# A change to a kernel

A Trainium2 kernel in Tile. Each change is traced through the code before it is run; then its result is given, and at the end why.

## The inputs

From the reference program:

~~~python
kernel_name = 'mk_gnn_resnorm_d2_gnn_r8_4ca959'
~~~

The reference program's inputs, by name, type and shape:

~~~text
x: float32 [1250, 512]
src: int32 [40000]
dst: int32 [40000]
edge_attr_64: float32 [40000, 64]
L0_gnn_ln1_g: float32 [512]
L0_gnn_ln1_b: float32 [512]
L0_gnn_Wl: float32 [512, 512]
L0_gnn_Wr: float32 [512, 512]
L0_gnn_att: float32 [8, 64]
L0_gnn_gat_bias: float32 [512]
L0_gnn_ln2_g: float32 [512]
L0_gnn_ln2_b: float32 [512]
L0_gnn_W1: float32 [512, 2048]
L0_gnn_b1: float32 [2048]
L0_gnn_W2: float32 [2048, 512]
L0_gnn_b2: float32 [512]
L1_gnn_W_e: float32 [64, 512]
L1_gnn_b_e: float32 [512]
L1_gnn_W1: float32 [512, 1024]
L1_gnn_b1: float32 [1024]
L1_gnn_g1: float32 [1024]
L1_gnn_beta1: float32 [1024]
L1_gnn_W2: float32 [1024, 512]
L1_gnn_b2: float32 [512]
L1_gnn_g2: float32 [512]
L1_gnn_beta2: float32 [512]
L1_gnn_eps: float32 []
~~~

## The kernel

This version passes the check below. Parts that the changes do not touch are left out, as marked.

~~~python
from contextlib import ExitStack
import concourse.bass as bass
import concourse.tile as tile
from concourse import mybir
from concourse._compat import with_exitstack
F32 = mybir.dt.float32
BF16 = mybir.dt.bfloat16
I32 = mybir.dt.int32
AF = mybir.ActivationFunctionType
OP = mybir.AluOpType
AX = mybir.AxisListType
PSUM = bass.MemoryType.PSUM
DRAM = bass.MemoryType.DRAM
P = 128
N = 1250
D = 512
HEADS = 8
CH = D // HEADS
# ... lines 19 to 21 left out
KD = D // P
NB = 10
PN = [128] * 9 + [98]
EP, ET = 125, 320
# ... lines 26 to 31 left out
TW = D + 2 * HEADS
BIG = 1e30
LN_EPS = 1e-5
NCH = [(0, 512), (512, 512), (1024, 226)]
@with_exitstack
def general_path(ctx, tc, x, src, dst, edge_attr, ln1_g, ln1_b, Wl, Wr, att, gat_bias,
# ... lines 38 to 65 left out
    const = ctx.enter_context(tc.tile_pool(name="const", bufs=1))
# ... lines 67 to 69 left out
    def row(ap, n, name, pool=const):
# ... lines 71 to 75 left out
    ident = const.tile([P, P], F32, name="ident")
    nc.vector.tensor_scalar(ident, jp, 0.0, None, op0=OP.is_equal)
# ... lines 78 to 87 left out
    ln_eps = const.tile([P, 1], F32, name="ln_eps")
# ... lines 89 to 93 left out
    first = const.tile([P, 3], F32, name="first")
# ... lines 95 to 102 left out
    cols = const.tile([P, 52], F32, name="cols")
    with tc.tile_pool(name="colsp", bufs=1) as cp, tc.tile_pool(name="colsq", bufs=1, space=PSUM) as cq:
        rows = cp.tile([52, P], F32, name="rows")
        at = 0
# ... lines 107 to 109 left out
        pt = cq.tile([P, 52], F32, name="pt")
# ... lines 111 to 119 left out
        nc.scalar.activation(rs, var, AF.Sqrt, bias=ln_eps)
        nc.vector.reciprocal(rs, rs)
    with tc.tile_pool(name="fillp", bufs=1) as fp:
# ... lines 123 to 134 left out
    with ExitStack() as s1:
        wp = s1.enter_context(tc.tile_pool(name="wp", bufs=1))
        np_ = s1.enter_context(tc.tile_pool(name="np", bufs=2))
        nq = s1.enter_context(tc.tile_pool(name="nq", bufs=1, space=PSUM))
# ... lines 139 to 143 left out
        sp = s1.enter_context(tc.tile_pool(name="sp", bufs=1))
        sw = s1.enter_context(tc.tile_pool(name="sw", bufs=1))
        sq = s1.enter_context(tc.tile_pool(name="sq", bufs=2, space=PSUM))
# ... lines 147 to 181 left out
        for t0 in range(0, ET, TG):
# ... lines 183 to 188 left out
            for t1 in range(t0, t0 + TG, 4):
                pr = sq.tile([EP, 4, P], F32, name="pr")
# ... lines 191 to 194 left out
                    same = sw.tile([EP, EP], BF16, name="same")
# ... lines 196 to 219 left out
        rs = np_.tile([P, NB], F32, name="rs", bufs=1)
        inverse_std(rs, mv[:, :, 1])
        for b in range(NB):
# ... lines 223 to 228 left out
            pt = nq.tile([P, KD, P], F32, name="pt1")
            for k in range(KD):
                nc.tensor.transpose(pt[:, k, :pn], h[:pn, k * P:(k + 1) * P], ident[:pn, :pn])
            hT = np_.tile([P, KD, P], F32, name="hT")
            nc.scalar.copy(hT[:, :, :pn], pt[:, :, :pn])
            for w, table in ((wl, xl_t), (wr, xr_t)):
                pm = nq.tile([P, D], F32, name="pm")
# ... lines 236 to 245 left out
    G = 8
    rec_read = None
    att_puts = []
    with ExitStack() as s2:
        ip = s2.enter_context(tc.tile_pool(name="ip", bufs=2))
        ep = s2.enter_context(tc.tile_pool(name="ep", bufs=2))
        eq = s2.enter_context(tc.tile_pool(name="eq", bufs=2, space=PSUM))
# ... lines 253 to 274 left out
        def same_dst(pool, psum, t0, n):
# ... lines 276 to 278 left out
            S = pool.tile([P, 4, P], F32, name="S")
# ... lines 280 to 282 left out
        for g0 in range(0, NT, G):
# ... lines 284 to 287 left out
            for q0 in range(0, g, 4):
# ... lines 289 to 294 left out
                xv = xr[:, :n, :]
# ... lines 296 to 318 left out
            pm = eq.tile([P, G * HEADS], F32, name="pm2", tag="ptr")
# ... lines 320 to 324 left out
            for q0 in range(0, g, 4):
                n = min(4, g - q0)
                t0 = g0 + q0
                S = same_dst(ep, eq, t0, n)
                xv = xl[:, q0:q0 + n, :].rearrange("p t (h c) -> p (t h) c", c=CH)
# ... lines 330 to 333 left out
                for j in range(n):
                    ps = eq.tile([P, D], F32, name="pnum", bufs=3)
# ... lines 336 to 359 left out
    with ExitStack() as s3:
        mp = s3.enter_context(tc.tile_pool(name="mp", bufs=1))
        mw = s3.enter_context(tc.tile_pool(name="mw", bufs=3))
        mq = s3.enter_context(tc.tile_pool(name="mq", bufs=2, space=PSUM))
        part = mp.tile([P, 3, TW + 1], F32, name="part")
# ... lines 365 to 454 left out
    with ExitStack() as s3:
        mp = s3.enter_context(tc.tile_pool(name="mp2", bufs=1))
        mw = s3.enter_context(tc.tile_pool(name="mw2", bufs=3))
        hp = s3.enter_context(tc.tile_pool(name="hp", bufs=2))
        hq = s3.enter_context(tc.tile_pool(name="hq", bufs=2, space=PSUM))
        rs = mp.tile([P, NB], F32, name="rs3")
# ... lines 461 to 463 left out
        for n0, nn in NCH:
            hT = hp.tile([P, KD, 512], F32, name="hT3", bufs=1)
# ... lines 466 to 484 left out
            for b in blocks:
                pn = PN[b]
                o = b * P - n0
                py = hq.tile([P, D], F32, name="py")
# ... lines 489 to 491 left out
                xv = x_sb[:pn, b, :]
# ... lines 493 to 498 left out
        for b in range(NB):
            pn = PN[b]
            xv = x_sb[:pn, b, :]
# ... lines 502 to 506 left out
    vp = ctx.enter_context(tc.tile_pool(name="vp", bufs=1))
# ... lines 508 to 512 left out
    with ExitStack() as s4:
        fp = s4.enter_context(tc.tile_pool(name="fp", bufs=3))
        fq = s4.enter_context(tc.tile_pool(name="fq", bufs=2, space=PSUM))
# ... lines 516 to 518 left out
        for t0 in range(0, NT, 4):
# ... lines 520 to 532 left out
            S = same_dst(fp, fq, t0, n)
# ... lines 534 to 540 left out
            for j in range(n):
                ps = fq.tile([P, D], F32, name="ps5")
# ... lines 543 to 551 left out
    with ExitStack() as s5:
        lp = s5.enter_context(tc.tile_pool(name="lp", bufs=1))
        lw = s5.enter_context(tc.tile_pool(name="lw", bufs=3))
        lq = s5.enter_context(tc.tile_pool(name="lq", bufs=2, space=PSUM))
        own = owners(lp)
        part = lp.tile([P, 3, D], F32, name="part5")
        for c, m in TC:
            nc.sync.dma_start(part[:m, c, :], aggc_t[c * P:c * P + m, :])
        hT = lp.tile([P, KD, N], F32, name="hT5")
# ... lines 561 to 603 left out
        for b in range(NB):
# ... lines 605 to 608 left out
            xv = x_sb[:pn, b, :]
            nc.vector.tensor_add(xv, xv, pt[:pn])
            row_stats(lw, mv, b, xv)
        rs = lp.tile([P, NB], F32, name="rs6")
# ... lines 613 to 619 left out
KB = [44, 40, 37, 35, 33, 32, 31, 29, 27, 25]
KO = [sum(KB[:b]) for b in range(NB)]
# ... lines 622 to 625 left out
CX = CH + 1
LEFT, RIGHT = 20, 44
MID = RIGHT - LEFT
XW = HEADS * CX
CN, GB = 5, 7
GN = 20
ORDER = range(NB - 1, -1, -1)
NEG = 1e38
# ... lines 634 to 638 left out
def gnn_kernel(ctx, tc, x, src, dst, edge_attr, ln1_g, ln1_b, Wl, Wr, att, gat_bias,
# ... lines 640 to 647 left out
    def scatter(table, idx, rows, bound, group):
        s = nc.gpsimd.indirect_dma_start(
            out=table, out_offset=bass.IndirectOffsetOnAxis(ap=idx, axis=0),
            in_=rows, in_offset=None, bounds_check=bound, oob_is_err=False)
        tc.declare_no_dep(s.ins, group=group, reason="rows are unique")
        tc.add_to_no_dep_group(group, s.ins)
        return s
    def gather(rows, table, idx):
        return nc.gpsimd.indirect_dma_start(
            out=rows, out_offset=None, in_=table,
# ... lines 658 to 662 left out
    const = ctx.enter_context(tc.tile_pool(name="const", bufs=1))
    def row(ap, n, name, pool=const):
        t = pool.tile([P, n], F32, name=name)
        nc.sync.dma_start(t, bass.AP(tensor=ap.tensor, offset=ap.offset, ap=[[0, P], [1, n]]))
        return t
    jp = const.tile([P, P], I32, name="jp")
    nc.gpsimd.iota(jp, pattern=[[1, P]], base=0, channel_multiplier=-1)
# ... lines 670 to 677 stand in the diff
            def __getattr__(self, name):
                def call(*args, **kw):
                    ins = getattr(engine, name)(*args, **kw)
                    if latest:
                        tc.add_manual_dep(ins.ins, latest["ins"].ins.name, no_sync, reason="order of the program")
# ... lines 683 to 692 left out
    cols = const.tile([P, 72], F32, name="cols")
# ... lines 694 to 696 left out
    order = const.tile([P, KD, P], F32, name="order")
    wr = const.tile([P, KD, D], F32, name="wr")
    nxr9 = const.tile([P, HEADS, CX], F32, name="nxr9")
    ncols = const.tile([P, 2 * KD], F32, name="ncols")
    src_v = src.rearrange("(e o) -> e o", o=1)
    def to_src(engine, s_f, s_n, b):
        ks = slice(KO[b], KO[b] + KB[b])
# ... lines 704 to 706 left out
    with ExitStack() as s0:
        kl = s0.enter_context(tc.tile_pool(name="kl", bufs=1))
        hT = kl.tile([P, KD, N], F32, name="hT")
        wl = kl.tile([P, KD, D], F32, name="wl")
        hn = kl.tile([P, NB, D], F32, name="hn")
        q_b = kl.tile([P, D], F32, name="q_b")
        so = kl.tile([P, NB, 4], F32, name="so")
        bad = kl.tile([P, 3], F32, name="bad")
        s_n = kl.tile([P, KB[NB - 1]], I32, name="s_n")
        s_f = kl.tile([P, KB[NB - 1]], F32, name="s_f")
        xn = kl.tile([P, D], F32, name="xn")
        xT = kl.tile([P, KD, P], F32, name="xT")
        rT = kl.tile([P, KD, P], F32, name="rT")
        ones = kl.tile([P, P], F32, name="ones")
        xs = [kl.tile([P, HEADS, CX], F32, name=f"xo{b}") for b in range(NB)]
        t = kl.tile([P, HEADS, CH], F32, name="t")
        kp = s0.enter_context(tc.tile_pool(name="kp", bufs=1))
        kq = s0.enter_context(tc.tile_pool(name="kq", bufs=1, space=PSUM))
        lq = s0.enter_context(tc.tile_pool(name="lq", bufs=2, space=PSUM))
        V, A, T = (inorder(e) for e in (nc.vector, nc.scalar, nc.tensor))
# ... lines 727 to 736 left out
        rows = kp.tile([72, P], F32, name="rows")
        at = 0
# ... lines 739 to 753 left out
        V.tensor_scalar(ident, jp, 0.0, None, op0=OP.is_equal)
        V.memset(ones, 1.0)
        V.memset(ln_eps, LN_EPS)
        same = kp.tile([P, 2, P], F32, name="same")
# ... lines 758 to 774 left out
        held = kp.tile([P, 1], F32, name="held")
        V.tensor_scalar(held, free, -1.0, 1.0, op0=OP.mult, op1=OP.add)
        past = kp.tile([P, 1], F32, name="past")
        V.tensor_scalar(past, free, float(KB[0]), None, op0=OP.mult)
# ... lines 779 to 781 left out
        V.tensor_scalar(f_d, ident[:EP, :EP], f_f, None, op0=OP.mult)
        pa = kq.tile([P, KD], F32, name="pa", tag="pka")
        T.transpose(pa, att_r, ident[:KD, :KD])
# ... lines 785 to 789 left out
        V.tensor_scalar(pos, ac, 0.0, None, op0=OP.is_gt)
# ... lines 791 to 799 left out
        line = kp.tile([P, NB], I32, name="line")
# ... lines 801 to 807 left out
        V.tensor_scalar(back_, back_, low_, None, op0=OP.add)
# ... lines 809 to 811 left out
        V.tensor_scalar(flip, rk, float(RIGHT), -2.0, op0=OP.is_ge, op1=OP.mult)
        V.tensor_scalar(sg, pos, 2.0, -1.0, op0=OP.mult, op1=OP.add)
        V.scalar_tensor_tensor(q, flip, 1.0, sg, op0=OP.add, op1=OP.mult)
        V.scalar_tensor_tensor(val, ac, 0.8, q, op0=OP.mult, op1=OP.mult)
        V.tensor_mul(ac, ac, sg)
# ... lines 817 to 823 stand in the diff
        ordering(0, val)
        rs = kp.tile([P, 2, NB], F32, name="rs")
        w_t = kp.tile([P, KD, D], F32, name="w_t")
        def stats(*blocks):
            for b in blocks:
# ... lines 829 to 831 left out
        def root(b0, b1_):
            A.activation(rs[:, 0, b0:b1_], mv[:, b0:b1_, 1], AF.Sqrt, bias=ln_eps)
        def spread(b0, b1_):
            V.reciprocal(rs[:, 0, b0:b1_], rs[:, 0, b0:b1_])
            V.scalar_tensor_tensor(rs[:, 1, b0:b1_], mv[:, b0:b1_, 0], -1.0, rs[:, 0, b0:b1_], op0=OP.mult, op1=OP.mult)
        def normed(engine, *blocks):
            for b in blocks:
                pn = PN[b]
                if engine is V:
                    V.tensor_scalar(hn[:pn, b, :], x_sb[:pn, b, :], mv[:pn, b, 0:1], rs[:pn, 0, b:b + 1],
                                    op0=OP.subtract, op1=OP.mult)
                else:
                    A.activation(hn[:pn, b, :], x_sb[:pn, b, :], AF.Identity,
                                 scale=rs[:pn, 0, b:b + 1], bias=rs[:pn, 1, b:b + 1])
                nc.sync.dma_start(hn_t[b * P:b * P + pn, :], hn[:pn, b, :])
        def turned(n0, nn):
            for k in range(KD):
                pt = lq.tile([P, 512], F32, name="pt1")
                for b in range(n0 // P, (n0 + nn + P - 1) // P):
                    pn = PN[b]
                    T.transpose(pt[:, b * P - n0:b * P - n0 + pn], hn[:pn, b, k * P:(k + 1) * P], ident[:pn, :pn])
                A.activation(hT[:, k, n0:n0 + nn], pt[:, :nn], AF.Identity,
                             scale=cols[:, 52 + k:53 + k], bias=cols[:, 56 + k:57 + k])
        pms = {}
        def product(b):
            pms[b] = pm = lq.tile([P, D], F32, name="pm")
            for k in range(KD):
                T.matmul(pm[:PN[b]], hT[:, k, b * P:b * P + PN[b]], wl[:, k, :], start=(k == 0), stop=(k == KD - 1))
        def taken(b):
            A.copy(xs[b][:PN[b], :, 1:], pms.pop(b)[:PN[b]].rearrange("p (h c) -> p h c", c=CH))
        def lin(*blocks):
            for b in blocks:
                o, pn = xs[b], PN[b]
                V.scalar_tensor_tensor(t[:pn], o[:pn, :, 1:], 0.25, q_b[:pn].rearrange("p (h c) -> p h c", c=CH),
                                       op0=OP.mult, op1=OP.mult)
                V.tensor_reduce(o[:pn, :, 0:1], t[:pn], axis=AX.X, op=OP.add)
                nc.sync.dma_start(xl_t[b * P:b * P + pn, :], o[:pn].rearrange("p h c -> p (h c)"))
# ... lines 869 to 873 left out
            pt = lq.tile([P, KD, P], F32, name="pt1")
# ... lines 875 to 878 left out
        for r in range(KD):
            pm = lq.tile([P, KD, P], F32, name="pm")
# ... lines 881 to 886 left out
        V.scalar_tensor_tensor(t4, all_, float(LEFT), t4, op0=OP.is_lt, op1=OP.add)
        V.scalar_tensor_tensor(t4, all_, float(RIGHT), t4, op0=OP.is_gt, op1=OP.add)
        V.scalar_tensor_tensor(t4, ac, 1e12, t4, op0=OP.is_gt, op1=OP.add)
# ... lines 890 to 894 left out
        pt = kq.tile([P, 72], F32, name="pt", tag="s")
# ... lines 896 to 938 left out
        V.tensor_tensor(d_f, d_i, d2_i, op=OP.is_gt)
# ... lines 940 to 998 left out
        first = kp.tile([P, NB], F32, name="first")
        V.tensor_scalar(first, kb, -1.0, float(E), op0=OP.mult, op1=OP.add)
        zero = kp.tile([1, HEADS, CX], F32, name="zero")
# ... lines 1002 to 1004 left out
        lin(4, 5)
        full = kp.tile([P, NB], F32, name="full")
        sl = so[:, NB - 1, :]
        V.scalar_tensor_tensor(sl[:, 0:1], sl[:, 0:1], held, past, op0=OP.mult, op1=OP.add)
        V.tensor_add(sl[:, 0:1], sl[:, 0:1], sv[:, 0:1])
        V.tensor_tensor(first, first, so[:, :, 0], op=OP.min)
        V.tensor_copy(w_i, first)
        gather(s_n, src_v, w_i[:, NB - 1:NB])
        V.tensor_copy(v_i, so[:, :, 2])
        V.scalar_tensor_tensor(sl[:, 2:3], sl[:, 2:3], held, sv[:, 2:3], op0=OP.mult, op1=OP.add)
        V.tensor_scalar(v_c, so[:, :, 2], float(N - 1), None, op0=OP.min)
        gather(xn, hn_t, v_c[:, NB - 1:NB])
# ... lines 1017 to 1021 left out
        product(7)
        taken(7)
        lin(6)
        skip = kp.tile([P, NB], F32, name="skip")
        V.tensor_sub(skip, so[:, :, 0], first)
        sh = kp.tile([P, NB, KB[0]], F32, name="sh")
        in_ = kp.tile([P, NB, KB[0]], F32, name="in_")
        shape = [P, NB, KB[0]]
        V.tensor_tensor(sh, kk[:, None, :].to_broadcast(shape), skip[:, :, None].to_broadcast(shape), op=OP.subtract)
        V.tensor_tensor(in_, sh, so[:, :, 1:2].to_broadcast(shape), op=OP.is_lt)
        V.scalar_tensor_tensor(ok, sh, 0.0, in_, op0=OP.is_ge, op1=OP.mult)
        lin(7)
        product(8)
        pb = kq.tile([1, 3], F32, name="pb", tag="s")
        T.matmul(pb, ones[:, 0:1], bad, start=True, stop=True)
        to_src(V, s_f, s_n, NB - 1)
        bad1 = kp.tile([1, 1], F32, name="bad1")
# ... lines 1039 to 1044 stand in the diff
        A.copy(sgn, q_b.rearrange("p (h c) -> p h c", c=CH)[:, :, LEFT:RIGHT])
        A.copy(undo, pu_)
        pg = kq.tile([P, KD], F32, name="pg", tag="s")
# ... lines 1048 to 1073 stand in the diff
            fdram = sa.enter_context(tc.tile_pool(name="fdram", bufs=1, space=DRAM))
            xb_t = fdram.tile([N + 1, D], F32, name="xb_t")
            xo_t = fdram.tile([NP, D], F32, name="xo_t")
            eps1 = row(eps, 1, "eps1", fast)
            nc.vector.tensor_scalar(eps1, eps1, 1.0, None, op0=OP.add)
            back = fast.tile([P, P], F32, name="back")
            nc.vector.tensor_scalar(back, jp, float(-V0), None, op0=OP.is_equal)
            lone = fast.tile([P, 1], F32, name="lone")
            nc.vector.tensor_scalar(lone, jp[:, 0:1], float(-VN), -0.1 * BIG, op0=OP.is_le, op1=OP.mult)
            s2 = sa.enter_context(ExitStack())
            early = {}
# ... lines 1085 to 1090 stand in the diff
        ap = s1.enter_context(tc.tile_pool(name="ap", bufs=1))
        sp = s1.enter_context(tc.tile_pool(name="sp", bufs=3))
        bp = s1.enter_context(tc.tile_pool(name="bp", bufs=1))
        aq = s1.enter_context(tc.tile_pool(name="aq", bufs=1, space=PSUM))
        V, A, T, G = (inorder(e) for e in (nc.vector, nc.scalar, nc.tensor, nc.gpsimd))
        def get(rows, table, idx):
            return G.indirect_dma_start(out=rows, out_offset=None, in_=table,
                                        in_offset=bass.IndirectOffsetOnAxis(ap=idx, axis=0))
        def heads(t):
            return t.rearrange("p (h c) -> p h c", c=CH)
        none = bp.tile([1, D], F32, name="none", tag="t")
        V.memset(none, -NEG)
        nc.sync.dma_start(xb_t[N:N + 1, :], none)
        low = ap.tile([P, HEADS], F32, name="low")
        V.memset(low, -0.1 * BIG)
        be_b = row(b_e, D, "be_b", ap)
        b2_1 = ap.tile([1, D], F32, name="b2_1")
# ... lines 1108 to 1113 stand in the diff
            for k in range(KD):
                after(nc.sync.dma_start(w1[:, k, :], W1[k * P:(k + 1) * P, :]), [ins], "behind the first gathers")
            for f in range(0, FF // P, 4):
                after(nc.sync.dma_start(w2[:, f:f + 4, :], W2[f * P:(f + 4) * P, :].rearrange("(f p) d -> p f d", p=P)),
                      [ins], "behind the first gathers")
        def normed_of(b):
            blk = dict(b=b, xn=bp.tile([P, D], F32, name="xn"))
            get(blk["xn"], hn_t, v_c[:, b:b + 1])
            return blk
        def slots_of(b):
# ... lines 1124 to 1126 left out
            for _ in range(3):
                yield
            to_src(V, s_f[:, 0:KB[b]], s_n[:, 0:KB[b]], b)
        def rows_of(blk):
            blk["xx"] = bp.tile([P, D], F32, name="xx", bufs=3)
            get(blk["xx"], x, v_c[:, blk["b"]:blk["b"] + 1])
        def place():
            yield "late"
            while held["ps"] == 2:
                yield
                yield "late"
            held["ps"] += 1
        def xr_of(blk):
            yield from place()
            pt = aq.tile([P, KD, P], F32, name="pt1", tag="pu", bufs=4)
            for k in range(KD):
                T.transpose(pt[:, k, :], blk["xn"][:, k * P:(k + 1) * P], ident)
            yield
            xT = bp.tile([P, KD, P], F32, name="xT", tag="t")
            for k in range(KD):
                A.activation(xT[:, k, :], pt[:, k, :], AF.Identity,
                             scale=ncols[:, k:k + 1], bias=ncols[:, KD + k:KD + k + 1])
            held["ps"] -= 1
            yield from place()
            pm = aq.tile([P, D], F32, name="pm", tag="pu", bufs=4)
# ... lines 1152 to 1158 stand in the diff
        def wr_order():
            w_t = w1[:, 0, :].rearrange("p (k d) -> p k d", k=KD)
            yield "late"
            pts = []
            for k in range(KD):
                pts.append(aq.tile([P, KD, P], F32, name="pt1", tag="pu", bufs=4))
                for r in range(KD):
                    T.transpose(pts[k][:, r, :], wr[:, r, k * P:(k + 1) * P], ident)
            yield
            for k in range(KD):
                A.copy(w_t[:, k, :], pts[k].rearrange("p r n -> p (r n)"))
            yield "late"
            pms = []
            for r in range(KD):
                pms.append(aq.tile([P, KD, P], F32, name="pm", tag="pu", bufs=4))
                for k in range(KD):
                    T.matmul(pms[r][:, k, :], w_t[:, k, r * P:(r + 1) * P], order[:, k, :], start=True, stop=True)
            yield
# ... lines 1177 to 1183 stand in the diff
            V.bn_stats(st, t)
            V.bn_aggr(mv, st)
            rs = sp.tile([P, 2], F32, name="rs")
            A.activation(rs[:, 0:1], mv[:, 1:2], AF.Sqrt, bias=ln_eps)
            yield
            V.reciprocal(rs[:, 0:1], rs[:, 0:1])
            V.scalar_tensor_tensor(rs[:, 1:2], mv[:, 0:1], -1.0, rs[:, 0:1], op0=OP.mult, op1=OP.mult)
            A.activation(o, t, AF.Identity, scale=rs[:, 0:1], bias=rs[:, 1:2])
        def head_of(blk):
            acc = blk["acc"]
            if "xx" not in blk:
                rows_of(blk)
            yield from place()
            pt = aq.tile([P, KD, P], F32, name="pt3", tag="pu", bufs=4)
            for k in range(KD):
                T.transpose(pt[:, k, :], acc[:, k * P:(k + 1) * P], ident)
            yield
            aT = bp.tile([P, KD, P], F32, name="aT")
            for k in range(KD):
                A.activation(aT[:, k, :], pt[:, k, :], AF.Identity, bias=gcols[:, k:k + 1])
            held["ps"] -= 1
            yield
            yield from place()
            px = aq.tile([P, KD, P], F32, name="px", tag="pu", bufs=4)
            for k in range(KD):
                T.matmul(px[:, k, :], aT[:, k, :], undo[:, k, :], start=True, stop=True)
            for _ in range(3):
                yield
            V.tensor_add(acc, px.rearrange("p k n -> p (k n)"), blk["xx"])
            held["ps"] -= 1
            held["head"] = 0
            while held["h"]:
                yield
            held["h"] = 1
            h = bp.tile([P, D], F32, name="h")
            yield from norm(blk["acc"], h)
            y = blk["xx"]
            V.tensor_add(y, y, blk["acc"])
            held["acc"] -= 1
            while held["hT"] == 2:
                yield
            held["hT"] += 1
            yield from place()
            pt = aq.tile([P, KD, P], F32, name="pt2", tag="pu", bufs=4)
            for k in range(KD):
                T.transpose(pt[:, k, :], h[:, k * P:(k + 1) * P], ident)
            held["h"] = 0
            yield
            hT = bp.tile([P, KD, P], F32, name="hT", bufs=2)
            for k in range(KD):
                A.activation(hT[:, k, :], pt[:, k, :], AF.Identity,
                             scale=cols[:, 60 + k:61 + k], bias=cols[:, 64 + k:65 + k])
# ... lines 1236 to 1242 stand in the diff
            for f in range(nf + 3):
                if f < nf:
                    pus.append(aq.tile([P, P], F32, name="pu", tag="pu", bufs=4))
                    for k in range(KD):
                        T.matmul(pus[f], w1[:, k, f * P:(f + 1) * P], hT[:, k, :], start=(k == 0), stop=(k == KD - 1))
                if 0 < f <= nf:
                    uTs.append(bp.tile([P, P], F32, name="uT", bufs=4))
                    A.activation(uTs[f - 1], pus[f - 1], AF.Gelu, bias=cols[:, f - 1:f])
                if f == nf:
                    held["hT"] -= 1
                    if not b:
                        A.activation(sp.tile([P, 1], F32, name="none_"), ln_eps, AF.Sqrt)
                if f >= 3:
                    T.matmul(py, uTs[f - 3], w2[:, f - 3, :], start=False, stop=(f == nf + 2))
                yield
            others.append(end_of(b, y, py))
# ... lines 1259 to 1264 stand in the diff
            nc.sync.dma_start(xo_t[b * P:(b + 1) * P, :], xo)
            xb = order.rearrange("p k n -> p (k n)")
            V.tensor_add(xb, xo, be_b)
            for _ in range(4 if b else 0):
                yield
# ... lines 1270 to 1272 left out
            tc.declare_no_dep(s.ins, group="xb", reason="rows are unique")
# ... lines 1274 to 1280 left out
        def step_others():
            if done and not held["head"]:
                held["head"] = 1
                others.append(head_of(done.pop(0)))
            for t in list(others):
                step(t)
        def step_lates():
            todo = list(lates)
            lates.clear()
# ... lines 1290 to 1296 stand in the diff
        def drain(what, most):
            while held[what] > most:
                step_others()
                part()
                step_lates()
        def scores(g, c):
            c0, cn = g["cuts"][c]
            xg = gp.tile([P, CN, XW], F32, name="xg")
            for j in range(cn):
                at = KO[g["b"]] + g["k0"] + c0 + j
                get(xg[:, j, :], xl_t, src_i[:, at:at + 1])
            z = ap.tile([P, CN, XW], F32, name="z")
            z4, x4 = (t.rearrange("p n (h c) -> p n h c", c=CX)[:, :cn] for t in (z, xg))
            nxr = g["blk"]["nxr"]
            for op, c_, d_ in ((OP.max, 0, RIGHT + 1), (OP.min, RIGHT + 1, CX)):
                V.tensor_tensor(z4[:, :, :, c_:d_], x4[:, :, :, c_:d_],
                                nxr[:, None, :, c_:d_].to_broadcast([P, cn, HEADS, d_ - c_]), op=op)
            zm = z4[:, :, :, LEFT + 1:RIGHT + 1]
            V.tensor_tensor(zm, zm, sgn[:, None, :, :].to_broadcast([P, cn, HEADS, MID]), op=OP.mult)
            V.tensor_reduce(g["S"][:, c0:c0 + cn, :].rearrange("p n h -> p (n h)"),
                            z[:, :cn, :].rearrange("p n (h c) -> p (n h) c", c=CX), axis=AX.X, op=OP.add)
            g["xg"].append(xg)
        def softmax(g):
            n, S, blk = g["n"], g["S"], g["blk"]
            m_old = blk["m"]
            m = sp.tile([P, HEADS], F32, name="m")
            V.tensor_reduce(m, S[:, :n, :].rearrange("p n h -> p h n"), axis=AX.X, op=OP.max)
            V.tensor_tensor(m, m, m_old, op=OP.max)
            V.tensor_copy(S[:, n, :], m_old)
            blk["m"] = m
            g["w"] = w = sp.tile([P, GN + 1, HEADS], F32, name="w")
            V.tensor_tensor(S[:, :n + 1, :], S[:, :n + 1, :], m[:, None, :].to_broadcast([P, n + 1, HEADS]),
                            op=OP.subtract)
            A.activation(w[:, :n + 1, :], S[:, :n + 1, :], AF.Exp)
# ... lines 1331 to 1357 stand in the diff
                drain("acc", 2)
                held["acc"] += 1
                blk["den"] = gd
                blk["acc"] = bp.tile([P, D], F32, name="acc", bufs=3)
                ins = A.copy(blk["acc"], pacc)
                if g["b"] == ORDER[0]:
                    load_ffn(ins)
                return
            acc = blk["acc"]
            den = sp.tile([P, HEADS], F32, name="den")
            V.tensor_mul(den, blk["den"], r)
            V.tensor_add(den, den, gd)
            blk["den"] = den
            if not g["last"]:
                V.tensor_mul(heads(acc), heads(acc), r[:, :, None].to_broadcast([P, HEADS, CH]))
                V.tensor_add(acc, acc, pacc)
                return
            rd = sp.tile([P, 2, HEADS], F32, name="rd")
            V.tensor_scalar(rd[:, 0, :], den, 1e-16, None, op0=OP.add)
            V.reciprocal(rd[:, 0, :], rd[:, 0, :])
            V.tensor_mul(rd[:, 1, :], rd[:, 0, :], r)
            if g["b"] == NB - 1:
                V.tensor_mul(heads(acc), heads(acc), r[:, :, None].to_broadcast([P, HEADS, CH]))
                V.tensor_add(acc, acc, pacc)
                pa = aq.tile([P, D], F32, name="pa", tag="pu", bufs=4)
                T.matmul(pa, back, acc, start=True, stop=True)
                pd = aq.tile([P, 2, HEADS], F32, name="pd", tag="pu", bufs=4)
                T.matmul(pd[:, 0, :], back, den, start=True, stop=True)
                T.matmul(pd[:, 1, :], back, blk["m"], start=True, stop=True)
                over["acc"] = ap.tile([P, D], F32, name="oacc")
                A.copy(over["acc"], pa)
                over["den"] = ap.tile([P, HEADS], F32, name="oden")
                A.copy(over["den"], pd[:, 0, :])
                over["m"] = ap.tile([P, HEADS], F32, name="om")
                A.activation(over["m"], pd[:, 1, :], AF.Identity, bias=lone)
                V.tensor_mul(heads(acc), heads(acc), rd[:, 0, :, None].to_broadcast([P, HEADS, CH]))
            else:
                V.tensor_mul(heads(acc), heads(acc), rd[:, 1, :, None].to_broadcast([P, HEADS, CH]))
                t = bp.tile([P, D], F32, name="t")
                V.tensor_mul(heads(t), heads(pacc), rd[:, 0, :, None].to_broadcast([P, HEADS, CH]))
                V.tensor_add(acc, acc, t)
            done.append(blk)
        over = {}
        groups = []
        for b in ORDER:
            cuts = [(0, 20), (20, 16), (36, 8)] if b == 0 else parts(KB[b], GN)
            for k0, n in cuts:
                groups.append(dict(b=b, k0=k0, n=n, first=(k0 == 0), last=(k0 + n == KB[b]), cuts=parts(n, CN), xg=[]))
        groups[0]["cuts"] = [(0, 2)] + [(2 + a, k) for a, k in parts(groups[0]["n"] - 2, CN)]
        blk = dict(b=ORDER[0], nxr=nxr9)
        before = merging = ahead = weighing = None
        for i, g in enumerate(groups):
            if g["first"]:
                if i:
                    blk, ahead = ahead, None
                blk["m"] = low
                if g["b"] == 0:
                    drain("acc", 2)
# ... lines 1416 to 1422 stand in the diff
                if c == nc_ - 1:
                    softmax(g)
                if c == 0:
                    if not i:
                        others.append(wr_order())
                    if g["first"] and g["b"] != ORDER[-1]:
                        others.append(slots_of(g["b"] - 1))
                        ahead = normed_of(g["b"] - 1)
# ... lines 1431 to 1436 stand in the diff
                    others.append(xr_of(ahead))
                step_others()
                todo = 0
                if weighing:
                    todo = len(before["cuts"]) - c if c == nc_ - 1 else 1
                quota = 4 if ready else 3
                for _ in range(todo):
# ... lines 1444 to 1459 stand in the diff
            part()
            step_lates()
        return V, A, T
    def begin(s2, early):
        er = s2.enter_context(tc.tile_pool(name="er", bufs=1, side="right"))
        early["ep"] = ep = s2.enter_context(tc.tile_pool(name="ep", bufs=2, side="right"))
# ... lines 1466 to 1483 left out
    def second(s2, early, xb_t, xo_t, eps1, back, V, A, T):
        vp = s2.enter_context(tc.tile_pool(name="vp", bufs=1))
        v1, v2, we, ep = (early[k] for k in ("v1", "v2", "we", "ep"))
        x_out = vp.tile([P, NB, D], F32, name="x_out")
        hT = vp.tile([P, KD, N], F32, name="hT5")
        z1 = vp.tile([P, 2 * KD, N], F32, name="z1")
        ready = {3: [(0, 512), (1152, N - 1152)], 6: [(512, 384)], 7: [(896, P)], 8: [(1024, P)]}
        order_ = [c for b in sorted(ready) for c in ready[b]]
        st1 = vp.tile([P, 2 * KD, len(order_), 6], F32, name="st1")
        lw = s2.enter_context(tc.tile_pool(name="lw2", bufs=2))
        lq = s2.enter_context(tc.tile_pool(name="lq2", bufs=1, space=PSUM))
        def first_dense(c, pool=None, T=nc.tensor, A=nc.scalar, V=nc.vector):
            n0, nn = c
            i = order_.index(c)
            for f in range(2 * KD):
                pz = (pool or lq).tile([P, 512], F32, name="pz")
                for k in range(KD):
                    T.matmul(pz[:, :nn], v1[:, k, f * P:(f + 1) * P], hT[:, k, n0:n0 + nn],
# ... lines 1502 to 1505 left out
        with ExitStack() as s3:
            xp_ = s3.enter_context(tc.tile_pool(name="xsp", bufs=9))
            eq = s3.enter_context(tc.tile_pool(name="eq", bufs=2, space=PSUM))
            hq = s3.enter_context(tc.tile_pool(name="hq", bufs=1, space=PSUM))
            pend = {u: ea for u, ea in zip(spans, early["features"])}
            def turn(b, e0, en, c0, cn, act=nc.scalar):
                at = spans.index((b, e0, en))
# ... lines 1513 to 1528 left out
            def edges(b, at0, cn, eaT, pd):
                for j in range(0, cn, 2):
# ... lines 1531 to 1538 left out
                    xv = xs[:, :m, :]
# ... lines 1540 to 1559 left out
            for n, (b, e0, en, c0, cn) in enumerate(units):
# ... lines 1561 to 1567 left out
                ahead = turn(*units[n + 1], nc.scalar if n else A) if n + 1 < len(units) else None
# ... lines 1569 to 1583 left out
        lp = s2.enter_context(tc.tile_pool(name="lp", bufs=1))
# ... lines 1585 to 1615 left out
        def add_back(f, i):
# ... lines 1617 to 1623 left out
            xv = x_out[:, full[0]:full[0] + nb, f * P:(f + 1) * P]
            V.tensor_add(xv, xv, pt[:, :nb, :])
            for b in blocks:
                pn = PN[b]
                if pn < P:
                    xv = x_out[:pn, b, f * P:(f + 1) * P]
# ... lines 1630 to 1642 left out
        rs = lp.tile([P, NB], F32, name="rs6")
# ... lines 1644 to 1689 left out
~~~

## The check

Each version is built for the chip and then run in the instruction-level simulator with its race detector on. The run must end, and the outputs must be finite and agree with the reference within bounds. A version can fail by a data race, a semaphore race, a deadlock, NaN or inf, wrong values, a read of memory that it has not written, or a refusal by the build. The simulator fills memory that was never written with NaN and refuses most reads of bytes that still belong to an earlier tile. Tile gives a tile its slot at its first write; tiles of one tag take their slots in the order in which the code first writes them, while other ready work may be reordered; a deadlock over slots is found when the kernel is built.

## Change 1, to the kernel above

~~~diff
--- before.py
+++ after.py
@@ -670,8 +670,7 @@
     ident = const.tile([P, P], F32, name="ident")
     ln_eps = const.tile([P, 1], F32, name="ln_eps")
     def inverse_std(rs, var):
-        nc.scalar.activation(rs, var, AF.Sqrt, bias=ln_eps[:rs.shape[0]])
-        nc.vector.reciprocal(rs, rs)
+        nc.gpsimd.tensor_scalar(rs, var, LN_EPS, -0.5, op0=OP.add, op1=OP.pow)
     def inorder(engine):
         latest = {}
         class Kept:
@@ -817,7 +816,7 @@
         V.tensor_scalar(t4, ac, 1e-12, None, op0=OP.is_lt)
         V.tensor_add(val, val, t4)
         V.tensor_scalar(rk, rk, low_, None, op0=OP.subtract)
-        orders = [order, *(kl.tile([P, KD, P], F32, name=f"order{i}") for i in range(2))]
+        orders = [order, *(kp.tile([P, KD, P], F32, name=f"order{i}") for i in range(2))]
         def ordering(i, v):
             for k in range(KD):
                 V.tensor_scalar(orders[i][:, k, :], jp, rk[:, k:k + 1], v[:, k:k + 1], op0=OP.is_equal, op1=OP.mult)
@@ -1039,6 +1038,26 @@
         V.tensor_reduce(bad1, pb, axis=AX.X, op=OP.max)
         V.tensor_scalar(flag, bad1, 1.0, None, op0=OP.min)
         taken(8)
+        pt = lq.tile([P, KD, P], F32, name="pt1")
+        for k in range(KD):
+            T.transpose(pt[:, k, :], xn[:, k * P:(k + 1) * P], ident)
+        A.mul(ncols, cols[:, 52:60], -1.0)
+        for k in range(KD):
+            A.activation(xT[:, k, :], pt[:, k, :], AF.Identity,
+                         scale=ncols[:, k:k + 1], bias=ncols[:, KD + k:KD + k + 1])
+        product(9)
+        taken(9)
+        lin(8, 9)
+        V.memset(nxr9[:, :, 0:1], -NEG)
+        pr = lq.tile([P, KD, P], F32, name="pt1")
+        for r in range(KD):
+            for k in range(KD):
+                T.matmul(pr[:, r, :], wr[:, k, r * P:(r + 1) * P], xT[:, k, :], start=(k == 0), stop=(k == KD - 1))
+        A.copy(rT, pr)
+        pm = lq.tile([P, KD, P], F32, name="pm")
+        for r in range(KD):
+            T.matmul(pm[:, r, :], rT[:, r, :], order[:, r, :], start=True, stop=True)
+        A.copy(nxr9[:, :, 1:], pm.rearrange("p k n -> p (k n)").rearrange("p (h c) -> p h c", c=CH))
         pu_ = lq.tile([P, KD, P], F32, name="pt1")
         for k in range(KD):
             T.transpose(pu_[:, k, :], orders[2][:, k, :], ident)
@@ -1048,26 +1067,6 @@
         for k in range(KD):
             T.matmul(pg[:, k:k + 1], order[:, k, :], cols[:, 68 + k:69 + k], start=True, stop=True)
         A.copy(gcols, pg)
-        A.mul(ncols, cols[:, 52:60], -1.0)
-        product(9)
-        taken(9)
-        lin(8, 9)
-        pt = lq.tile([P, KD, P], F32, name="pt1")
-        for k in range(KD):
-            T.transpose(pt[:, k, :], xn[:, k * P:(k + 1) * P], ident)
-        for k in range(KD):
-            A.activation(xT[:, k, :], pt[:, k, :], AF.Identity,
-                         scale=ncols[:, k:k + 1], bias=ncols[:, KD + k:KD + k + 1])
-        V.memset(nxr9[:, :, 0:1], -NEG)
-        pr = lq.tile([P, KD, P], F32, name="pt1")
-        for r in range(KD):
-            for k in range(KD):
-                T.matmul(pr[:, r, :], wr[:, k, r * P:(r + 1) * P], xT[:, k, :], start=(k == 0), stop=(k == KD - 1))
-        A.copy(rT, pr)
-        pm = lq.tile([P, KD, P], F32, name="pm")
-        for r in range(KD):
-            T.matmul(pm[:, r, :], rT[:, r, :], order[:, r, :], start=True, stop=True)
-        A.copy(nxr9[:, :, 1:], pm.rearrange("p k n -> p (k n)").rearrange("p (h c) -> p h c", c=CH))
     def short_path():
         with ExitStack() as sa:
             fast = sa.enter_context(tc.tile_pool(name="fast", bufs=1))
@@ -1085,6 +1084,7 @@
             with ExitStack() as s1:
                 V, A, T = attention(s1, xb_t, xo_t, back, lone, lambda: begin(s2, early))
             second(s2, early, xb_t, xo_t, eps1, back, V, A, T)
+    H2 = P // 2
     def attention(s1, xb_t, xo_t, back, lone, follow):
         sg = s1.enter_context(ExitStack())
         gp = sg.enter_context(tc.tile_pool(name="gp", bufs=GB, side="right"))
@@ -1108,6 +1108,8 @@
         nc.sync.dma_start(b2_1, b2[None, :])
         one = ap.tile([1, P], F32, name="one")
         V.memset(one, 1.0)
+        fold = ap.tile([P, H2], F32, name="fold")
+        V.tensor_add(fold, ident[:, 0:H2], ident[:, H2:P])
         w1 = ap.tile([P, KD, FF], F32, name="w1")
         w2 = ap.tile([P, FF // P, D], F32, name="w2")
         def load_ffn(ins):
@@ -1152,7 +1154,7 @@
             for k in range(KD):
                 T.matmul(pm, xT[:, k, :], wr[:, k, :], start=(k == 0), stop=(k == KD - 1))
             yield
-            blk["nxr"] = nxr = bp.tile([P, HEADS, CX], F32, name="nxr", bufs=2)
+            blk["nxr"] = nxr = bp.tile([P, HEADS, CX], F32, name="nxr") if blk["b"] % 2 == 0 else nxr9
             A.copy(nxr[:, :, 1:], heads(pm))
             held["ps"] -= 1
             V.memset(nxr[:, :, 0:1], -NEG)
@@ -1177,7 +1179,7 @@
             for r in range(KD):
                 A.copy(wr[:, r, :], pms[r].rearrange("p k n -> p (k n)"))
         done, ready, going, others, lates = [], [], [], [], []
-        held = dict(acc=0, hT=0, head=0, h=0, ps=0)
+        held = dict(acc=0, hT=0, head=0, h=0, ps=0, py=0)
         def norm(t, o):
             mv = sp.tile([P, 2], F32, name="mv2")
             st = sp.tile([P, 6], F32, name="st2")
@@ -1236,7 +1238,8 @@
             held["ps"] -= 1
             ready.append((blk["b"], y, hT))
         def body_of(b, y, hT):
-            py = aq.tile([P, D], F32, name="py", bufs=2)
+            py = aq.tile([P, D], F32, name="py")
+            held["py"] = 1
             nf = FF // P
             pus, uTs = [], []
             T.matmul(py, one, b2_1, start=True, stop=False)
@@ -1259,6 +1262,7 @@
         def end_of(b, y, py):
             yield
             V.tensor_add(y, y, py)
+            held["py"] = 0
             xo = bp.tile([P, D], F32, name="xo")
             yield from norm(y, xo)
             yield
@@ -1290,7 +1294,7 @@
             for t in todo:
                 step(t)
         def part():
-            if not going and ready:
+            if not going and ready and not held["py"]:
                 going.append(body_of(*ready.pop(0)))
             if going and next(going[0], 0) == 0:
                 going.pop()
@@ -1331,27 +1335,44 @@
         def row_of(g, j):
             c = [i for i, (c0, cn) in enumerate(g["cuts"]) if c0 <= j < c0 + cn][0]
             return g["xg"][c][:, j - g["cuts"][c][0], :].rearrange("p (h c) -> p h c", c=CX)[:, :, 1:]
-        def add_up(g, j):
-            T.matmul(heads(g["pacc"]), ident, row_of(g, j), start=(j == 0), stop=(j == g["n"] - 1))
+        def add_up(g, j, i):
+            row = row_of(g, j)
+            for k in range(2):
+                r = slice(k * H2, k * H2 + H2)
+                T.matmul(heads(g["sums"][i * H2:i * H2 + H2, k, :]), ident[r, r], row[r], start=not g["at"][i],
+                         stop=g["at"][i] == g["rows"][i] - 1)
+            g["at"][i] += 1
         def weigh(g):
             w, n = g["w"], g["n"]
             g["gd"] = gd = sp.tile([P, HEADS], F32, name="gd")
             V.tensor_reduce(gd, w[:, :n, :].rearrange("p n h -> p h n"), axis=AX.X, op=OP.add)
-            g["pacc"] = aq.tile([P, D], F32, name="pacc", bufs=2)
+            g["sums"] = aq.tile([P, 2, D], F32, name="sums")
+            g["at"], g["rows"] = [0, 0], [sum((cn + 1 - i) // 2 for _, cn in g["cuts"]) for i in range(2)]
             for c, (c0, cn) in enumerate(g["cuts"]):
                 na = 1 if g is groups[-1] else (cn + c % 2) // 2
                 xv = g["xg"][c][:, na:cn, :].rearrange("p n (h c) -> p n h c", c=CX)[:, :, :, 1:]
                 V.tensor_mul(xv, xv, w[:, c0 + na:c0 + cn, :, None].to_broadcast([P, cn - na, HEADS, CH]))
-                for j in range(c0, c0 + cn):
-                    if j < c0 + na:
-                        xv = row_of(g, j)
-                        for h in range(HEADS):
-                            A.activation(xv[:, h, :], xv[:, h, :], AF.Copy, scale=w[:, j, h:h + 1])
+                for j in range(c0, c0 + na):
+                    xv = row_of(g, j)
+                    for h in range(HEADS):
+                        A.activation(xv[:, h, :], xv[:, h, :], AF.Copy, scale=w[:, j, h:h + 1])
                     if g["quota"] > 0:
                         g["quota"] -= 1
                         part()
-                    add_up(g, j)
+                while g["quota"] > 0:
+                    g["quota"] -= 1
+                    part()
+                for j in range(cn):
+                    add_up(g, c0 + j // 2 if j % 2 else c0 + cn - 1 - j // 2, j % 2)
                 yield
+        def taken(g):
+            g["ab"] = [bp.tile([P, D], F32, name="ab0", tag="t"), bp.tile([P, D], F32, name="ab1")]
+            for k in range(2):
+                A.copy(g["ab"][k], g["sums"][:, k, :])
+        def folded(g):
+            g["pacc"] = pacc = aq.tile([P, D], F32, name="pacc")
+            for k in range(2):
+                T.matmul(pacc[k * H2:k * H2 + H2, :], fold, g["ab"][k], start=True, stop=True)
         def merge(g):
             blk, r, gd, pacc = g["blk"], g["w"][:, g["n"], :], g["gd"], g["pacc"]
             if "acc" not in blk:
@@ -1416,7 +1437,7 @@
                     held["acc"] += 1
                     blk.update(over)
             g["blk"] = blk
-            g["S"] = sp.tile([P, GN + 1, HEADS], F32, name="S")
+            g["S"] = sp.tile([P, GN + 1, HEADS], F32, name="S", bufs=2)
             nc_ = len(g["cuts"])
             for c in range(nc_):
                 scores(g, c)
@@ -1431,6 +1452,8 @@
                     if g is groups[-1]:
                         rows_of(blk)
                     weighing = weigh(before) if before else None
+                    if merging:
+                        taken(merging)
                 if c == min(1, nc_ - 1) and merging:
                     merge(merging)
                 if c == 2 and g["first"] and ahead:
@@ -1444,16 +1467,22 @@
                     before["quota"] = quota
                     next(weighing, 0)
                     quota = before["quota"]
+                if c == 0 and merging:
+                    folded(merging)
                 for _ in range(quota):
                     part()
                 step_lates()
             merging, before = before, g
+        taken(merging)
+        folded(merging)
         merge(merging)
         before["quota"] = 0
         for _ in weigh(before):
             pass
         sg.close()
         follow()
+        taken(before)
+        folded(before)
         merge(before)
         while going or done or ready or others:
             step_others()
~~~

### Trace

**Step 1. The hunks.**
- `inverse_std` becomes one GpSimd `tensor_scalar`, add then pow.
- `order0` and `order1` move from `kl` to `kp`.
- The `xn` transpose, `product(9)`, `lin(8, 9)` and the `nxr9` block move in front of `pu_`.
- `H2` = 64, and `fold` is a new [128, 64] tile in `ap`.
- `nxr` gets one `bp` slot for even blocks; odd blocks use `nxr9`.
- `py` goes to one slot, guarded by `held["py"]`.
- `pacc` accumulation becomes `sums` [P, 2, D], copied by `taken` to `ab0` (tag "t") and `ab1`, then added by `folded` into `pacc`.
- `S` goes to bufs=2.
- `taken` and `folded` calls enter the main loop and the tail.

**Step 2. inverse_std.** It computes (var + 1e-5)^-0.5, the same value as Sqrt then reciprocal. The printed operand `mv[:, :, 1]` belongs to calls in `general_path`, which has an `inverse_std` of its own. The changed one has no call site inside this kernel. The Trainium skill does not say whether pow is available there. No fault is shown.

**Step 3. Prelude moves.** `kp` and `kl` both live until `s0` closes, so `orders[2]` survives to `T.transpose(pu_...)`. `ncols` is now written by `A.mul` ahead of the activations that read it. `xn` is gathered before this point. `order` is written by `ordering(0, val)`, earlier. In the "pt1" rotation, `pt` is read by A before `pr`, and `pr` is read by `A.copy(rT, pr)`; each tile's readers are issued before the slot is wanted again. "pm" goes 8, 9, then the order product, each emptied in turn. This hunk closes.

**Step 4. PSUM banks.** "pu" takes 4, `py` 1, `sums` 4096 bytes = 2, and `pacc` 1. The total is 8, as before (4 + 2 + 2), so it fits.

**Step 5. Do the half matmuls collide or clear each other?** For input half k the operands start at partition 64k, the output is `sums[i*64:i*64+64, k, :]`, and k picks the bank. Row tile 0 writes only bank 0, row tile 64 only bank 1. The PSUM page requires exactly that of different row tiles, and it lets column tiles share a bank. `start=not g["at"][i]` clears bank k on the two quadrants of half i only, so i=0 and i=1 do not disturb each other.

Counts for cn=5: j=0..4 gives rows 4, 0, 3, 1, 2 with i = 0,1,0,1,0. That is three and two, equal to (5+1)//2 and 5//2. For cn=4 the rows are 3, 0, 2, 1. Every row is added once, and stop falls on the last.

**Step 6. Is the fold right?** `fold[p, m]` is 1 for p=m and p=m+64. So `pacc[64k+m] = ab[k][m] + ab[k][m+64]`, which is sums[m,k] + sums[64+m,k], the whole sum for partition 64k+m. Both matmuls use K=128, M=64 and separate quadrants. The values are right.

**Step 7. nxr9 and py.** Block 7's `xr_of` is issued during block 8, after all of block 9's scores have read `nxr9`. Block 6's tile follows block 8's readers likewise. For `py`, `held["py"] = 1` is set at the first step of `body_of`, and `end_of` clears it after its `tensor_add`. `drain` steps both lists, so the Python loop moves on. Both close.

**Step 8. Space.** `ab1` adds 2048 and `fold` 256 bytes; `nxr` gives back 2080 and `S` 672. The sum shrinks.

**Step 9. Is `pacc` set before `merge`?** `folded(merging)` comes at c=0 after `merge`'s place; `merge` runs at `c == min(1, nc_ - 1)`. Only nc_=1 would read a missing `pacc`. A greedy split of 25 gives 20 and 5, but that 5 is group 1, where `merging` is None. No other block leaves 5 or fewer. The order holds under either kind of split.

**Step 10. Who else uses tag "t" in `bp`, with one slot?** `none`, `xT` in `xr_of`, `t` in `merge`, and now `ab0`. Between `taken(merging)`, which writes `ab0`, and `folded(merging)`, which last reads it, stand `step_others()` and the first piece of `weigh`. Can `step_others()` write `xT` there?

`xr_of(ahead)` is appended at c=2 of a block's first group. Its first step yields "late"; `step_lates` at the end of c=2 issues the transposes. The next `step_others()` writes `xT`. With four cuts that is c=3, and `pm` reads it at the end of c=3, before the next `taken`. With three cuts the next `step_others()` is at c=0 of the following group, after `taken(merging)`.

**Step 11. How many cuts has a first group?** `parts` is left out. A printed clue exists: the group (20, 16) of block 0. A greedy split would be 5, 5, 5, 1, and at c=3 `na = (1 + 1) // 2 = 1`, leaving `V.tensor_mul` on `na:cn` with zero rows. An even split gives 4, 4, 4, 4. The even one fits passing code better, though it is not proven. Then 27 splits into 13 and 14, and 13 makes three cuts. Block 8's first group is i=2 with nc_=3.

**Step 12. The run at i=3, c=0, under the even split.** `merging` is g1 and `before` is g2. The issue order is:
- A writes `ab0` and `ab1` from g1's sums.
- `step_others()`: A writes `xT`, which needs the slot of `ab0`.
- `weigh(g2)`, first cut of 4: na = 2, A scales two rows, T runs `add_up`.
- `folded(g1)`: T reads `ab0`.

The slot is free only after the T matmul of `folded`. `T` is `inorder`, so this matmul follows the `add_up` matmuls. These read the rows scaled by A. `A` is `inorder`, so the scaling follows the write of `xT`. The write of `xT` waits for the slot. The cycle is closed: xT, fold matmul, add_up, A scaling, xT. Reordering cannot break it, since `add_manual_dep` pins both queues and the first writes of tag "t" follow code order. In the old code no tile of this tag was held across `step_others()` with its reader issued later.

**Step 13. The tail.** `taken(before)` and `folded(before)` stand next to each other, as do those for `merging`. After `follow()`, `before["sums"]` is still in `aq`, which `s1` keeps open. No fault.

**Step 14. Weighing.** The arithmetic, banks and counts are sound. The riskiest access is `ab0` on tag "t": with a three-cut first group it deadlocks over the slot at build time, on every schedule. With four cuts everywhere it would pass. The zero-row argument speaks for the even split. The forecast is a deadlock, with doubt because `parts` is not printed.

Verdict before the run: it deadlocks (chance of passing: 36 in 100).

### Result

The version deadlocked.

~~~text
DeadlockException: Deadlock detected!
Tile xT_1289 (needed by I-1290, InstActivation from kernel.py::679) is waiting for a slot of tag 't' of pool 'bp' (bufs=1); all of that tag's slots are held by ab0_1282.
Tile xg_1536 (needed by I-1539, InstDMACopy from kernel.py::679) is waiting for a slot of tag 'xg' (without tag= or offset=, a tile's tag is its name) of pool 'gp' (bufs=7); all of that tag's slots are held by xg_1088, xg_1150, xg_1203, xg_1264, xg_1330, xg_1408, xg_1469.
If the tiles on a line above must be live at the same time, raise bufs= for their tag or give some of them another tag.
  line 1715, in kernel: with _tile.TileContext(nc) as tc:
~~~

## Trying a fix

Steps 10 and 12 found this fault: xT_1289 waits for tag "t" of bp, bufs=1, held by ab0_1282; the xg_1536 wait likely follows from it. The copies need a slot that nothing writes between taken and folded: z of ap, written only in scores, without added space.

~~~diff
--- before.py
+++ after.py
@@ -1367,5 +1367,6 @@
                 yield
         def taken(g):
-            g["ab"] = [bp.tile([P, D], F32, name="ab0", tag="t"), bp.tile([P, D], F32, name="ab1")]
+            ab = ap.tile([P, 2, D], F32, name="ab", tag="z")
+            g["ab"] = [ab[:, k, :] for k in range(2)]
             for k in range(2):
                 A.copy(g["ab"][k], g["sums"][:, k, :])
~~~

The fold matmuls are issued before the next scores writes z, so the slot has no owner whose reader comes behind a later writer. The 4096 bytes of ab fit in z's 10400, and ab1's 2048 bytes vanish. The new wait is of the vector queue on the fold, whose inputs are all issued earlier. Left open is a delayed xT against t in merge. A pass is likelier than not. Chance of passing: 75 in 100.

The patched version passed the check.

The run confirms that moving the copies off tag "t" cures the fault for the check; the patched version was not run on a chip. "The new wait is of the vector queue" is incomplete: the copies on A also wait for the reduce in `scores` that reads `z`. Given up is the overlap of the copies and the fold with the uses of `z`. A tag of its own for `ab0` would break this cycle too, at 2048 bytes more than change 1; it was not run, and whether it fits is not shown.

## Why change 1 failed

The rule that decides it comes from the stated check: a tile gets its slot at its first write, and first writes of one tag follow code order. So a one-slot tag is safe only if the last read of its tile does not depend on work that waits for the tag's next first write. The fixed order on A and T comes from `inorder`.

Before the change, `pacc` was accumulated in PSUM by `add_up`, so no copy of the sums took a "t" slot across `step_others()`.

On a chip. The build stops while the instructions are being ordered, so no program exists and nothing reaches a chip.

The trace in hindsight. Step 12 decided it, with step 10 finding the shared tag. Recounted: at i=3 `merging` is g1 and `before` g2; 13 rows make cuts 4, 4, 5, so na = 2 at the first.

Two statements went further than their evidence. Step 12's "no tile of this tag was held across `step_others()`" skipped the wait in `place()` at `held["ps"] == 2`, which can stretch the life of `xT`. Step 14's "With four cuts everywhere it would pass" skipped the same wait, and so did the four-cut timing in step 10 on which it rests.

Step 11 rested on the left-out `parts`. The message fits its even split: three `xg` tiles precede the one before `ab0_1282`, as three cuts of g2 would. Step 2 took the changed `inverse_std` to have call sites; nothing calls it, so the patched version passed with its `pow` line in place, but no run tested it.

To carry over. When a new tile joins a one-slot tag and a coroutine step runs between its write and its last read, follow the coroutine to see whether it first writes a tile of that tag there. Then check whether the in-order queues, together with the data that their instructions wait for, put the reader that frees the slot behind that write.
